# A change to a kernel

A Trainium2 kernel in raw Bass. Each change is traced through the code before it is run; then its result is given, and at the end why.

## The inputs

From the reference program:

~~~python
kernel_name = 'mk_seq_postln_d1_jaxref_r8_1c47c1'
_drawn_inputs = setup_inputs
def setup_inputs(seed: int=0):
    np.random.seed(seed)
    _w = jnp.asarray
    def _L0_attn_setup():
        import jax, jax.numpy as jnp
        import numpy as np
        NUM_HEADS = 16
        WINDOW_SIZE = 32
        key = jax.random.key(seed)
        ks = jax.random.split(key, 5)
        B, S, H = (2, 256, 128)
        scale = 0.02
        return {'x': jax.random.normal(ks[0], (B, S, H), dtype=jnp.float32), 'Wq': jax.random.normal(ks[1], (H, H), dtype=jnp.float32) * scale, 'bq': jnp.zeros((H,), dtype=jnp.float32), 'Wk': jax.random.normal(ks[2], (H, H), dtype=jnp.float32) * scale, 'bk': jnp.zeros((H,), dtype=jnp.float32), 'Wv': jax.random.normal(ks[3], (H, H), dtype=jnp.float32) * scale, 'bv': jnp.zeros((H,), dtype=jnp.float32), 'Wo': jax.random.normal(ks[4], (H, H), dtype=jnp.float32) * scale, 'bo': jnp.zeros((H,), dtype=jnp.float32)}
    _L0_attn_in = _L0_attn_setup()
    def _L0_ffn_setup():
        import jax, jax.numpy as jnp
        import numpy as np
        D = 128
        H = 512
        E = 8
        TOPK = 2
        CAP_F = 1.25
        key = jax.random.key(seed)
        ks = jax.random.split(key, 6)
        sc = 0.02
        return {'x': jax.random.normal(ks[0], (4, 256, D), jnp.float32), 'Wg': jax.random.normal(ks[1], (D, E), jnp.float32) * sc, 'bg': jnp.zeros((E,), jnp.float32), 'W1': jax.random.normal(ks[2], (E, D, H), jnp.float32) * sc, 'W2': jax.random.normal(ks[3], (E, D, H), jnp.float32) * sc, 'W3': jax.random.normal(ks[4], (E, H, D), jnp.float32) * sc}
    _L0_ffn_in = _L0_ffn_setup()
    _d = {'L0_attn_x': _L0_attn_in['x'], 'L0_attn_Wq': _L0_attn_in['Wq'], 'L0_attn_bq': _L0_attn_in['bq'], 'L0_attn_Wk': _L0_attn_in['Wk'], 'L0_attn_bk': _L0_attn_in['bk'], 'L0_attn_Wv': _L0_attn_in['Wv'], 'L0_attn_bv': _L0_attn_in['bv'], 'L0_attn_Wo': _L0_attn_in['Wo'], 'L0_attn_bo': _L0_attn_in['bo'], 'L0_ffn_Wg': _L0_ffn_in['Wg'], 'L0_ffn_bg': _L0_ffn_in['bg'], 'L0_ffn_W1': _L0_ffn_in['W1'], 'L0_ffn_W2': _L0_ffn_in['W2'], 'L0_ffn_W3': _L0_ffn_in['W3']}
    _x0 = _d['L0_attn_x']
    _d['L0_attn_x'] = jax.random.normal(jax.random.fold_in(jax.random.key(seed), 1), (4, 512, 128), dtype=_x0.dtype)
    del _x0
    return _d
def setup_inputs(seed=0):
    import zlib
    import numpy as np
    out = dict(_drawn_inputs(seed))
    spreads = {'L0_attn_bq': (0.0, 0.8),
     'L0_attn_bk': (0.0, 0.8),
     'L0_attn_bv': (0.0, 0.379),
     'L0_attn_bo': (0.0, 0.1),
     'L0_ffn_bg': (0.0, 0.8)}
    factors = {'L0_attn_Wq': 8.0,
     'L0_attn_Wk': 8.0,
     'L0_attn_Wv': 6.36,
     'L0_ffn_Wg': 8.0,
     'L0_ffn_W1': 8.0,
     'L0_ffn_W2': 8.0,
     'L0_ffn_W3': 8.0}
    for name, (base, spread) in spreads.items():
        noise = np.random.default_rng([zlib.crc32(name.encode()), seed]).standard_normal(out[name].shape)
        drawn = base * np.exp(spread * noise) if base else spread * noise
        out[name] = jnp.asarray(drawn.astype(out[name].dtype))
    for name, factor in factors.items():
        out[name] = (out[name] * factor).astype(out[name].dtype)
    return out
~~~

## The kernel

This version passes the check below. Parts that the changes do not touch are left out, as marked.

~~~python
from contextlib import ExitStack
import numpy as np
import concourse.bass as bass
from concourse import mybir
ALU = mybir.AluOpType
ACT = mybir.ActivationFunctionType
AX = mybir.AxisListType.X
F32 = mybir.dt.float32
F32R = mybir.dt.float32r
FP16 = mybir.dt.float16
BF16 = mybir.dt.bfloat16
I32 = mybir.dt.int32
P = 128
B, S, D = 4, 512, 128
T = B * S
NT = T // P
NH, HD = 16, 8
HG, NG = 4, 4
HALF = 16
QB, KW = 32, 64
UB = 8
UT = UB * QB
NU = T // UT
PAIRS = [(0, 2), (1, 3), (4, 6), (5, 7)]
SP = S + 2 * HALF
NTERM = 3
KR = NTERM * HG * HD
OC = 2 * HG * HD + 2
E, H, CAP = 8, 512, 320
HC = H // P
# ... lines 31 to 37 stand in the diff
SCALE = float(HD) ** -0.5
EPS = 1e-5
def constants():
# ... lines 41 to 50 left out
    half = np.zeros((P, 4 * P + QB + (S // QB) * KW), np.uint16)
# ... lines 52 to 58 left out
    for half in range(2):
        for i, pair in enumerate(PAIRS):
# ... lines 61 to 82 left out
def layer_kernel(nc, x, w_proj, b_rows, W1, W2, W3, c_half, c_aux, c_f32, c_disp, out):
    x_d = x.rearrange("b (t p) d -> b p t d", p=P)
    out_d = out.rearrange("b (t p) d -> b p t d", p=P)
    disp = nc.dram_tensor("dispatched", [E * CAP + 2 * T, ROW], F32).ap()
# ... lines 87 to 97 stand in the diff
            return ctx.enter_context(nc.semaphore(name))
        def sb(name, shape, dt, c=ctx):
            return c.enter_context(nc.sbuf_tensor(name, shape, dt))
        def ps(name, dt=F32):
            return ctx.enter_context(nc.psum_tensor(name, [P, 512], dt))
        w_hi = sb("w_hi", [P, E, 3 * H], F32R)
# ... lines 104 to 110 stand in the diff
        mv = sb("mv", [P, 4, 2], F32)
        vareps = sb("vareps", [P, 4], F32)
        rstd = sb("rstd", [P, 4], F32)
        mhalf = sb("mhalf", [P, 4], F32)
        shift = sb("shift", [P, 4], F32)
        actx = ExitStack()
        x_sb = sb("x_sb", [P, NT, D], F32, actx)
        xT_hi = sb("xT_hi", [P, 2, SP], FP16, actx)
        xT_lo = sb("xT_lo", [P, 2, SP], FP16, actx)
        wp_hi = sb("wp_hi", [P, 4, D], FP16, actx)
        wp_lo = sb("wp_lo", [P, 4, D], FP16, actx)
# ... lines 122 to 124 left out
        wg, bias = w_proj_sb[:, 4 * D:4 * D + E], w_proj_sb[:, 4 * D + E:4 * D + E + 3]
# ... lines 126 to 130 left out
        p32 = sb("p32", [P, 2, 512], F32, actx)
        p_hi = sb("p_hi", [P, 2, 512], FP16, actx)
        p_lo = sb("p_lo", [P, 2, 512], FP16, actx)
        o32 = sb("o32", [P, 2, NG * 64], F32, actx)
        o_hi = sb("o_hi", [P, 4, 2, P], FP16, actx)
        o_lo = sb("o_lo", [P, 4, 2, P], FP16, actx)
        rden = sb("rden", [P, NG, 2], F32, actx)
        rmask = sb("rmask", [P, NG, 2, HG], F32, actx)
        nmax = sb("nmax", [P, 2, UB * NG], F32, actx)
        nmax2 = sb("nmax2", [P, 2, UB * NG], BF16, actx)
        mT = sb("mT", [96, 2, P], BF16, actx)
        at_hi = sb("at_hi", [P, UT], FP16, actx)
        at_lo = sb("at_lo", [P, UT], FP16, actx)
        res = sb("res", [P, 2, D], F32, actx)
        x2T = sb("x2T", [P, S], F32, actx)
        half = sb("half", [P, 4 * P + QB + (S // QB) * KW], BF16, actx)
        identb, tri, onehot = half[:, 0:P], half[:, P:2 * P], half[0:QB, 2 * P:3 * P]
        merge = half[:, 3 * P:3 * P + QB].bitcast(FP16)
        mask = half[0:QB, 3 * P + QB:3 * P + QB + (S // QB) * KW].rearrange("j (b k) -> j b k", k=KW)
        aux = sb("aux", [96, 2, 4, NG, P], BF16, actx)
        ones = sb("ones", [P, P], BF16, actx)
# ... lines 152 to 157 left out
        label = sb("label", [P, TR, E], BF16, actx)
        seq = sb("seq", [P, TR, E], F32, actx)
        base = sb("base", [P, E], F32, actx)
        slot = sb("slot", [P, 2, TR], F32, actx)
        flat = sb("flat", [P, 2, TR], F32, actx)
        valid = sb("valid", [P, 2, TR], F32, actx)
# ... lines 164 to 170 stand in the diff
        xe = sb("xe", [P, 4, 3, ROW], F32, ectx)
        xeT_hi = sb("xeT_hi", [P, 2, CAP], F32R, ectx)
# ... lines 173 to 184 left out
        s_bank = [ps("s_bank0"), ps("s_bank1")]
        t_bank = [ps("t_bank0"), ps("t_bank1")]
        o_bank = [ps("o_bank0"), ps("o_bank1")]
        m_bank = [ps("m_bank0"), ps("m_bank1")]
        def mb(use):
            return m_bank[spare[use] % 2]
        def count(*use):
            return spare[use] + 1
        x_in = [sem(f"x_in{b}") for b in range(B)]
        wp_in, consts_in, aux_in, rows_in = map(sem, ("wp_in", "consts_in", "aux_in", "rows_in"))
        mT_rows, ret_rows = sem("mT_rows"), sem("ret_rows")
        zeroed, dram_set = sem("zeroed"), sem("dram_set")
        wp_split_hi, wp_split = sem("wp_split_hi"), sem("wp_split")
        spare_filled, spare_free = sem("spare_filled"), sem("spare_free")
# ... lines 199 to 202 left out
        qx_ve, qx_act, qx_gp = sem("qx_ve"), sem("qx_act"), sem("qx_gp")
        vx_hi_done = sem("vx_hi_done")
        s_filled, s_maxed = sem("s_filled"), sem("s_maxed")
        nmax_hi, nmax_split = sem("nmax_hi"), sem("nmax_split")
        t_filled, p32_done, p_hi_done, p_lo_done = map(sem, ("t_filled", "p32_done", "p_hi_done", "p_lo_done"))
        o_filled, o32_done, o_hi_done, o_lo_done = map(sem, ("o_filled", "o32_done", "o_hi_done", "o_lo_done"))
        at_hi_done = sem("at_hi_done")
        bo_added = sem("bo_added")
        var_done, rstd_done, x2_done, x2b_done = map(sem, ("var_done", "rstd_done", "x2_done", "x2b_done"))
        gap_done, egap_done, label_done = map(sem, ("gap_done", "egap_done", "label_done"))
        slot_done, index_done, rows_done, x2a_rows = map(sem, ("slot_done", "index_done", "rows_done", "x2a_rows"))
        sent = [sem(f"sent{i}") for i in range(len(GROUPS))]
        w_in = [sem(f"w_in{i}") for i in range(3)]
        w_hi_done, w_split = sem("w_hi_done"), sem("w_split")
# ... lines 217 to 226 left out
        def expand_wait(engine, u, half):
            engine.wait_ge(q3_in, 16 * NTERM * (u // 2 + 1))
            if u >= 2:
                engine.wait_ge(t_filled, 4 * (u - 2) + 2 * half + 2)
        def expand_aps(u, half, h):
            first = (u % 2) * UB + 4 * half
            src = q3[:, :, first * QB:(first + 4) * QB].rearrange("p g (b q) -> p g b q", q=QB)
            return src, qx[:, u % 2, :, 4 * half:4 * half + 4, h * QB:(h + 1) * QB]
# ... lines 235 to 238 left out
        def _(sp):
# ... lines 240 to 263 left out
            def w_load(n):
                e, part = divmod(n, 3)
                if n >= 3:
                    sp.wait_ge(w_split, n - 2)
                dst, src = w_raw[:, n % 3, :], (W1, W2, W3)[part][e]
                if part == 2:
                    dst, src = dst.rearrange("p (c d) -> p c d", c=HC), src.rearrange("(c p) d -> p c d", p=P)
                sp.dma_start(dst, src).then_inc(w_in[part], 16)
# ... lines 272 to 275 left out
            sp.dma_start(aux[:].rearrange("p a b c d -> p (a b c d)"), c_aux.bitcast(BF16)).then_inc(aux_in, 16)
            sp.dma_start(rows[:], b_rows.partition_broadcast(P)).then_inc(rows_in, 16)
            sp.dma_start(disp[0:E * CAP, :], c_disp).then_inc(dram_set, 16)
# ... lines 279 to 289 stand in the diff
                    parts_read(b, 0)
            for e in range(E):
                if e == 0:
                    for i, (_, n) in enumerate(GROUPS):
                        sp.wait_ge(sent[i], 16 * 2 * n)
# ... lines 295 to 308 left out
        def _(gp):
# ... lines 310 to 330 left out
            def w_split_third(n):
                e, part = divmod(n, 3)
                gp.wait_ge(w_in[part], 16 * (e + 1))
                cols = slice(part * H, (part + 1) * H)
                gp.wait_ge(w_hi_done, n + 1)
                gp.tensor_tensor(w_lo[:, e, cols], w_raw[:, n % 3, :], w_hi[:, e, cols].bitcast(F32),
                                 ALU.subtract).then_inc(w_split, 1)
            def o_low(n):
                j = n % 4
                gp.wait_ge(o_hi_done, n + 1)
                gp.tensor_tensor(o_lo[:, j].rearrange("p s (g c) -> p s g c", g=NG),
                                 o32[:, n % 2, :].rearrange("p (g s c) -> p s g c", g=NG, s=2),
                                 o_hi[:, j].rearrange("p s (g c) -> p s g c", g=NG),
                                 ALU.subtract).then_inc(o_lo_done, 1)
            steps = [1]
            def link(ins):
                steps[0] += 1
# ... lines 348 to 360 stand in the diff
                link(gp.tensor_scalar(f, pos[:, :, 0:n], -float(CAP), float(E * CAP), ALU.mult, ALU.add))
                link(gp.tensor_tensor(f, f, sl, ALU.add))
                link(gp.tensor_tensor(f, f, table(SM_FLAT), ALU.subtract))
# ... lines 364 to 371 stand in the diff
                gp.wait_ge(index_done, i + 1)
                gp.wait_ge(rows_done, i + 1)
# ... lines 374 to 384 stand in the diff
                gp.tensor_tensor(xb, xb, rows[:, 0:D].unsqueeze(1).to_broadcast([P, TR, D]), ALU.add).then_inc(bo_added, 1)
            expand(0, 0)
# ... lines 387 to 412 stand in the diff
                for j in range(3):
                    n = P if j < 2 else 64
                    gp.indirect_dma_start(
                        back, bass.IndirectOffsetOnAxis(ap=ret[0:n, e % 4, j:j + 1], axis=0),
                        ye[0:n, e % 2, j, :], None).then_inc(returned[e % 2], 16)
            for b in range(B + 1):
                if b < B:
                    gp.wait_ge(y_in[b], 32)
                    gp.tensor_tensor(y01[:, b, 0], y01[:, b, 0], y01[:, b, 1], ALU.add).then_inc(y_sum, 1)
# ... lines 422 to 429 left out
        def _(act):
            def o_high(n):
                act.wait_ge(o32_done, n + 1)
                if n % 4 == 0 and n >= 4:
                    act.wait_ge(spare_filled, count("AT", n // 4 - 1))
                act.activation(o_hi[:, n % 4].rearrange("p s (g c) -> p s g c", g=NG),
                               o32[:, n % 2, :].rearrange("p (g s c) -> p s g c", g=NG, s=2), ACT.Copy).then_inc(o_hi_done, 1)
            def prepare(what, i):
# ... lines 438 to 440 left out
                if what in "qk":
# ... lines 442 to 445 left out
                    act.activation(qk_hi[:, c, :], mb((what, i))[:, :], ACT.Identity,
                                   bias=bias[:, c:c + 1]).then_inc(qk_hi_done, 1)
                if what == "V":
                    act.wait_ge(spare_filled, count(what, i))
                    v = mb((what, i))[:, :].rearrange("p (a c) -> p a c", c=32)
                    act.activation(vx_hi[0:64, i % 2, :, 0:32], v[0:64], ACT.Copy).then_inc(vx_hi_done, 1)
                    act.activation(vx_hi[64:128, i % 2, :, 32:64], v[64:128], ACT.Copy).then_inc(vx_hi_done, 1)
            def expand(u, half):
                expand_wait(act, u, half)
                src, dst = expand_aps(u, half, 2)
                act.activation(dst, src, ACT.Copy, scale=small[0:KR, SM_ROW + 2:SM_ROW + 3]).then_inc(qx_act, 1)
            act.wait_ge(wp_in, 16)
            act.activation(wp_hi[:].rearrange("p a b -> p (a b)"), w_proj_sb[:, 0:4 * D], ACT.Copy).then_inc(wp_split_hi, 1)
            act.wait_ge(consts_in, 32)
            act.wait_ge(zeroed, 19)
            for what in ("xT", "q", "k"):
# ... lines 462 to 507 stand in the diff
            def expert_out(e):
                act.wait_ge(w3_done, HC * (e + 1))
                if e >= 2:
                    act.wait_ge(yb_filled, e - 1)
                act.activation(yT[:, e % 2, :], o_bank[e % 2][:, 0:CAP], ACT.Copy).then_inc(yT_done, 1)
# ... lines 513 to 537 left out
        def _(ve):
            steps = [0]
            def link(ins):
                steps[0] += 1
                ins.then_inc(chain, 1)
                ve.wait_ge(chain, steps[0])
# ... lines 544 to 564 left out
            def expand(u, half):
                expand_wait(ve, u, half)
                for h in range(2):
                    src, dst = expand_aps(u, half, h)
                    ve.tensor_scalar(dst, src, small[0:KR, SM_ROW + h:SM_ROW + h + 1], None, ALU.mult).then_inc(qx_ve, 1)
            def low_p(n):
                ve.wait_ge(p_hi_done, n + 1)
                if n >= 2:
                    ve.wait_ge(o_filled, n - 1)
                ve.tensor_tensor(p_lo[:, n % 2, :], p32[:, n % 2, :], p_hi[:, n % 2, :],
                                 ALU.subtract).then_inc(p_lo_done, 1)
            def normalise_first(n):
                ve.wait_ge(o_filled, n + 1)
                o = o_bank[n % 2][:, 0:NG * OC].rearrange("p (g c) -> p g c", g=NG)
                steps[0] += 1
                ve.reciprocal(rden[:], o[:, :, 64:66]).then_inc(chain, 1)
            def normalise(n):
                ve.wait_ge(chain, steps[0])
                o = o_bank[n % 2][:, 0:NG * OC].rearrange("p (g c) -> p g c", g=NG)
                link(ve.tensor_tensor(rmask[:], rden[:].unsqueeze(3).to_broadcast([P, NG, 2, HG]),
                                      small[:, SM_HEAD:SM_HEAD + HG].unsqueeze(1).unsqueeze(1).to_broadcast([P, NG, 2, HG]),
                                      ALU.mult))
                if n >= 2:
                    ve.wait_ge(o_lo_done, n - 1)
                ve.tensor_tensor(o32[:, n % 2, :].rearrange("p (g a c) -> p g a c", g=NG, a=8),
                                 o[:, :, 0:64].rearrange("p g (a c) -> p g a c", a=8),
                                 rmask[:].rearrange("p g s h -> p g (s h)").unsqueeze(3).to_broadcast([P, NG, 8, HD]),
                                 ALU.mult).then_inc(o32_done, 1)
            def route(i):
# ... lines 594 to 600 left out
                ve.tensor_tensor(g, mb(("LG", i))[:, 0:n * E].rearrange("p (t e) -> p t e", e=E),
                                 rows[:, D:D + E].unsqueeze(1).to_broadcast([P, n, E]), ALU.add).then_inc(spare_free, 1)
                ve.wait_ge(spare_free, count("LG", i))
                rev = small[:, SM_REV:SM_REV + E].unsqueeze(1).to_broadcast([P, n, E])
                for k in range(2):
# ... lines 606 to 610 left out
                    if k == 0:
                        link(ve.scalar_tensor_tensor(out=g, in0=pick[:, 0, 0:n], scalar=-3.0e38, in1=g,
                                                     op0=ALU.mult, op1=ALU.add))
                ve.tensor_tensor(label[:, 0:n], pick[:, 0, 0:n], pick[:, 1, 0:n], ALU.add).then_inc(label_done, 1)
# ... lines 615 to 621 stand in the diff
                link(ve.tensor_tensor(seq[:, 0:n], m[:, 0:n * E].rearrange("p (t e) -> p t e", e=E),
                                      base[:].unsqueeze(1).to_broadcast([P, n, E]), ALU.add))
                ve.tensor_tensor(base[:], m[:, TR * E:TR * E + E], base[:], ALU.add).then_inc(spare_free, 1)
# ... lines 625 to 631 left out
                ve.wait_ge(egap_done, i + 1)
                if i == 0:
                    ve.wait_ge(x2a_rows, 1)
                ve.wait_ge(x2b_done, i + 1)
                link(ve.tensor_scalar(wgt[:, 0, 0:n], egap[:, 0:n], 1.0, None, ALU.add))
                xa, xb = x2a[:, first:first + n, D], x2b[:, off:off + n, D]
                link(ve.reciprocal(xa, wgt[:, 0, 0:n]))
                ve.tensor_tensor(xb, xa, egap[:, 0:n], ALU.mult).then_inc(rows_done, 1)
            for what in ("xT", "q", "k"):
# ... lines 641 to 706 stand in the diff
                                 ALU.subtract).then_inc(xeT_split, 1)
                if e >= 4:
                    ve.wait_ge(returned[e % 2], 48 * ((e - 4) // 2 + 1))
                ve.wait_ge(xe_in[e % 4], 32 * (e // 4 + 1))
                ve.tensor_copy(ret[:, e % 4, 0:2], xe[:, e % 4, 0:2, D + 1]).then_inc(ret_done, 1)
                ve.tensor_copy(ret[0:64, e % 4, 2:3], xe[0:64, e % 4, 2, D + 1:D + 2]).then_inc(ret_done, 1)
# ... lines 713 to 750 left out
        def _(pe):
            def spare_bank(use):
                if spare[use] >= 2:
                    pe.wait_ge(spare_free, spare[use] - 1)
                return mb(use)
# ... lines 756 to 793 left out
            def output(n):
                u, j = divmod(n, 4)
                pe.wait_ge(p_lo_done, n + 1)
                if j == 0:
                    pe.wait_ge(spare_free, count("V", u))
                if n >= 2:
                    pe.wait_ge(o32_done, n - 1)
                for g in range(NG):
                    o = o_bank[n % 2][:, g * OC:(g + 1) * OC]
                    hi, lo = p_hi[:, n % 2, g * P:(g + 1) * P], p_lo[:, n % 2, g * P:(g + 1) * P]
                    pe.matmul(o, hi, vx_hi[:, u % 2, j * NG + g, :], start=True, stop=False)
                    pe.matmul(o, hi, vx_lo[:, u % 2, j * NG + g, :], start=False, stop=False)
                    mm = pe.matmul(o, lo, vx_hi[:, u % 2, j * NG + g, :], start=False, stop=True)
                mm.then_inc(o_filled, 1)
            def prepare(what, i):
# ... lines 809 to 813 left out
                if what in "qk":
# ... lines 815 to 821 left out
                    mm = pe.matmul(m[:, :], wp_lo[:, c, :], xh, start=False, stop=True)
                if what == "V":
                    for k, (first, _) in enumerate(PAIRS):
# ... lines 825 to 829 left out
                        mm = pe.matmul(o, xl, wp_hi[:, 2, :], start=False, stop=True)
                mm.then_inc(spare_filled, 1)
            pe.wait_ge(consts_in, 32)
# ... lines 833 to 895 stand in the diff
                    pe.wait_ge(spare_free, len(spare))
                if e >= 1:
                    pe.wait_ge(xeT_split, e)
                for j in range(3):
                    n = P if j < 2 else 64
                    mm = pe.transpose(m_bank[0][:, j * P:j * P + n], xe[0:n, e % 4, j, 0:D], f32c[0:n, 0:n])
                mm.then_inc(xeT_filled, 1)
            def up(m):
# ... lines 904 to 911 stand in the diff
                for bank, first in ((s_bank[m % 2], 0), (t_bank[m % 2], H)):
                    cols = slice(first + c * P, first + (c + 1) * P)
                    pe.matmul(bank[:, 0:CAP], w_hi[:, e, cols], xh, start=True, stop=False)
                    pe.matmul(bank[:, 0:CAP], w_hi[:, e, cols], xl, start=False, stop=False)
                    mm = pe.matmul(bank[:, 0:CAP], w_lo[:, e, cols], xh, start=False, stop=True)
                mm.then_inc(ab_filled, 1)
            def down(m):
# ... lines 919 to 922 left out
                cols = slice(2 * H + c * P, 2 * H + (c + 1) * P)
# ... lines 924 to 928 left out
            def expert_back(e):
# ... lines 930 to 932 left out
                for j in range(3):
                    n = P if j < 2 else 64
                    mm = pe.transpose(m_bank[1][0:n, j * D:(j + 1) * D], yT[:, e % 2, j * P:j * P + n], ident)
                mm.then_inc(yb_filled, 1)
            expert_in(0)
            for m in range(HC * E + LAG + 1):
# ... lines 939 to 941 left out
                    expert_in(m // HC + 1)
                if LAG <= m < HC * E + LAG:
# ... lines 944 to 972 stand in the diff
    from concourse.bass_utils import run_bass_kernel_spmd
    nc = bacc.Bacc("TRN2", target_bir_lowering=False, num_devices=1)
    biases = [np.asarray(v).reshape(D, 1) for v in (L0_attn_bq, L0_attn_bk, L0_attn_bv)]
# ... lines 976 to 991 left out
~~~

## The check

Each version is built for the chip and then run in the instruction-level simulator with its race detector on. The run must end, and the outputs must be finite and agree with the reference within bounds. A version can fail by a data race, a semaphore race, a deadlock, NaN or inf, wrong values, a read of memory that it has not written, or a refusal by the build. The simulator fills memory that was never written with NaN and refuses most reads of bytes that still belong to an earlier tile. The race detector takes semaphore waits and drains, with what follows from them, as order. Queue order serves between TensorE's matmuls and transposes, except in the row-tile case below; on another engine it does not order a compute instruction's write after an earlier compute instruction's read, whatever the distance. It also counts as data races, when nothing orders them, two engines on one PSUM bank and 32-partition quadrant, reads included; two matmuls from different row tiles of one tiling mode into one bank and quadrant; and two Pool instructions in which different Q7 cores both read or both write the same 16 partitions, the cores being counted from each operand's start partition. A wait on an engine's compute instruction covers its earlier compute instructions. Most reads of SBUF or PSUM bytes last written under another tensor's name are refused, padding included.

## Change 1, to the kernel above

~~~diff
--- before.py
+++ after.py
@@ -31,7 +31,10 @@
 ROW = D + 2
 TR = S // P
 GROUPS = [(0, 4), (4, 4), (8, 4), (12, 2), (14, 2)]
-ROUNDS = NU + 3
+SPU = 4
+LAG_K, LAG_O, LAG_H = 4, 5, 6
+STEPS = SPU * (NU + 3)
+RING = 8
 SM_HEAD, SM_ROW, SM_REV, SM_TOK, SM_DUMP, SM_FLAT, SM = 0, 4, 8, 16, 32, 64, 96
 LAG = 3
 BIG = -1.0e30
@@ -87,11 +90,8 @@
     back = nc.dram_tensor("returned", [2 * T + E * CAP, D], F32).ap()
     parts = nc.dram_tensor("qk_parts", [B, 2, 2, P, S], FP16).ap()
     order = [("xT", 0), ("q", 0), ("k", 0)]
-    for u in range(ROUNDS):
-        for j in range(4):
-            order += [use for use in after_step(u, j) if use[0] in PSUM_USES]
-        if u < NU:
-            order += [("mT", u)]
+    for s in range(STEPS):
+        order += [use for use in after_step(s) if use[0] in PSUM_USES]
     spare = {use: n for n, use in enumerate(order)}
     with ExitStack() as ctx:
         def sem(name):
@@ -104,7 +104,7 @@
         w_lo = sb("w_lo", [P, E, 3 * H], F32R)
         w_raw = sb("w_raw", [P, 3, H], F32)
         x2a = sb("x2a", [P, NT, ROW], F32)
-        x2b = sb("x2b", [P, TR, ROW], F32)
+        x2b = sb("x2b", [P, RING, ROW], F32)
         f32c = sb("f32c", [P, P + SM], F32)
         ident, small = f32c[:, 0:P], f32c[:, P:P + SM]
         stats = sb("stats", [P, 4, 6], F32)
@@ -164,7 +164,7 @@
         gap = sb("gap", [P, TR], F32, actx)
         egap = sb("egap", [P, TR], F32, actx)
         wgt = sb("wgt", [P, 2, TR], F32, actx)
-        index = sb("index", [P, 2, TR], I32, actx)
+        index = sb("index", [P, 2, RING], I32, actx)
         zero = sb("zero", [P, D], F32, actx)
         actx.close()
         ectx = ExitStack()
@@ -279,11 +279,10 @@
             sp.wait_ge(zeroed, 1)
             sp.dma_start(back[0:2 * T, :].rearrange("(p r) d -> p r d", p=P),
                          zero[:].unsqueeze(1).to_broadcast([P, 2 * T // P, D])).then_inc(dram_set, 16)
-            for u in range(NU):
-                for i in range(3):
-                    w_load(3 * u + i)
-                b = u // 2 + 1
-                if u % 2 == 0 and b < B:
+            for n in range(3 * E):
+                w_load(n)
+                if n % 4 == 2 and n // 4 + 1 < B:
+                    b = n // 4 + 1
                     parts_write(b, 0)
                     parts_write(b, 1)
                     parts_read(b, 1)
@@ -348,13 +347,12 @@
                 ins.then_inc(gp_chain, 1)
                 gp.wait_ge(gp_chain, steps[0])
             def expand(u, half):
-                if u < NU:
-                    expand_wait(gp, u, half)
-                    src, dst = expand_aps(u, half, 3)
-                    gp.tensor_scalar(dst, src, small[0:KR, SM_ROW + 3:SM_ROW + 4], 1.0, ALU.mult, ALU.mult).then_inc(qx_gp, 1)
-            def send(i):
+                expand_wait(gp, u, half)
+                src, dst = expand_aps(u, half, 3)
+                gp.tensor_scalar(dst, src, small[0:KR, SM_ROW + 3:SM_ROW + 4], 1.0, ALU.mult, ALU.mult).then_inc(qx_gp, 1)
+            def send_indices(i):
                 first, n = GROUPS[i]
-                off = first % TR
+                off = first % RING
                 f, v, sl, ix = flat[:, :, 0:n], valid[:, :, 0:n], slot[:, :, 0:n], index[:, :, off:off + n]
                 table = lambda at: small[:, at:at + 2 * NT].rearrange("p (k t) -> p k t", k=2)[:, :, first:first + n]
                 gp.wait_ge(slot_done, i + 1)
@@ -364,8 +362,8 @@
                 link(gp.tensor_scalar(v, sl, float(CAP), 1.0, ALU.is_le, ALU.mult))
                 link(gp.tensor_tensor(f, f, v, ALU.mult))
                 link(gp.tensor_tensor(f, f, table(SM_DUMP), ALU.add))
-                if i >= 1 and off == 0:
-                    gp.wait_ge(sent[i - 1], 16 * 2 * GROUPS[i - 1][1])
+                if first >= RING:
+                    gp.wait_ge(sent[first // TR - 2], 16 * 2 * TR)
                 link(gp.tensor_copy(ix, f))
                 gp.tensor_scalar(x2b[:, off:off + n, D + 1], small[:, SM_TOK + first:SM_TOK + first + n], float(T), 1.0,
                                  ALU.add, ALU.mult).then_inc(index_done, 1)
@@ -374,11 +372,12 @@
                 gp.wait_ge(x2b_done, i + 1)
                 if i == 0:
                     gp.wait_ge(dram_set, 32)
-                for t in range(n):
-                    for k in range(2):
-                        gp.indirect_dma_start(
-                            disp, bass.IndirectOffsetOnAxis(ap=index[:, k, off + t:off + t + 1], axis=0),
-                            x2a[:, first + t, :] if k == 0 else x2b[:, off + t, :], None).then_inc(sent[i], 16)
+            def send(i, t, k):
+                first = GROUPS[i][0]
+                off = first % RING + t
+                gp.indirect_dma_start(
+                    disp, bass.IndirectOffsetOnAxis(ap=index[:, k, off:off + 1], axis=0),
+                    x2a[:, first + t, :] if k == 0 else x2b[:, off, :], None).then_inc(sent[i], 16)
             def add_bias(b):
                 gp.wait_ge(spare_filled, count("xT", b))
                 xb = x_sb[:, b * TR:(b + 1) * TR, :]
@@ -387,26 +386,27 @@
             expand(0, 1)
             gp.wait_ge(rows_in, 16)
             add_bias(0)
-            for u in range(ROUNDS):
-                for j in range(4):
-                    if 1 <= u <= NU and j < 3:
-                        w_split_third(3 * (u - 1) + j)
-                    if 1 <= u <= NU and j >= 1:
-                        o_low(4 * (u - 1) + j - 1)
-                    if j == 2 and u + 1 < NU:
-                        expand(u + 1, 0)
-                    for what, i in after_step(u, j):
-                        if what == "WO":
-                            gp.wait_ge(var_done, i + 1)
-                            gp.tensor_tensor(rstd[:, 0:2], vareps[:, 0:2], mhalf[:, 0:2], ALU.pow).then_inc(rstd_done, 1)
-                        if what == "q":
-                            add_bias(i)
-                        if what == "RK":
-                            send(i)
-                if 1 <= u <= NU:
-                    o_low(4 * (u - 1) + 3)
-                if u + 1 < NU:
-                    expand(u + 1, 1)
+            to_send = []
+            for s in range(STEPS):
+                if 0 <= s - LAG_H < SPU * NU:
+                    o_low(s - LAG_H)
+                for what, i in after_step(s - 1):
+                    if what == "WO":
+                        gp.wait_ge(var_done, i + 1)
+                        gp.tensor_tensor(rstd[:, 0:2], vareps[:, 0:2], mhalf[:, 0:2], ALU.pow).then_inc(rstd_done, 1)
+                    if what == "q":
+                        add_bias(i)
+                    if what == "RK":
+                        send_indices(i)
+                        to_send += [(i, t, k) for t in range(GROUPS[i][1]) for k in range(2)]
+                if split_in(s) is not None:
+                    w_split_third(split_in(s))
+                if s < SPU * (NU - 1) and s % SPU >= 2:
+                    expand(s // SPU + 1, s % SPU - 2)
+                now = 1 if s < SPU * NU else 2 if s < STEPS - 5 else len(to_send)
+                for tile in to_send[:now]:
+                    send(*tile)
+                to_send = to_send[now:]
             for e in range(E):
                 gp.wait_ge(ye_done, 3 * (e + 1))
                 gp.wait_ge(ret_done, 2 * (e + 1))
@@ -462,46 +462,42 @@
                 prepare(what, 0)
             expand(0, 0)
             expand(0, 1)
-            for u in range(ROUNDS):
-                for j in range(4):
-                    if 1 <= u <= NU:
-                        n = 4 * (u - 1) + j
-                        act.wait_ge(t_filled, n + 1)
-                        if n >= 2:
-                            act.wait_ge(p_lo_done, n - 1)
-                            act.wait_ge(o_filled, n - 1)
-                        act.activation(p32[:, n % 2, :], t_bank[n % 2][:, :], ACT.Exp, scale=SCALE).then_inc(p32_done, 1)
-                        act.activation(p_hi[:, n % 2, :], t_bank[n % 2][:, :], ACT.Exp, scale=SCALE).then_inc(p_hi_done, 1)
-                        if j >= 1:
-                            o_high(n - 1)
-                        if j < 3:
-                            w = 3 * (u - 1) + j
-                            act.wait_ge(w_in[w % 3], 16 * (w // 3 + 1))
-                            act.activation(w_hi[:, w // 3, (w % 3) * H:(w % 3 + 1) * H], w_raw[:, w % 3, :],
-                                           ACT.Copy).then_inc(w_hi_done, 1)
-                    if j == 2 and u + 1 < NU:
-                        expand(u + 1, 0)
-                    for what, i in after_step(u, j):
-                        if what in ("xT", "q", "k", "V"):
-                            prepare(what, i)
-                        if what == "AT":
-                            act.wait_ge(spare_filled, count(what, i))
-                            act.activation(at_hi[:], mb((what, i))[:, 0:UT], ACT.Identity, bias=bias[:, 2:3]).then_inc(at_hi_done, 1)
-                        if what == "copy":
-                            first, n = GROUPS[i]
-                            off = first % TR
-                            act.wait_ge(x2_done, first + n)
-                            if i >= 1 and off == 0:
-                                act.wait_ge(sent[i - 1], 16 * 2 * GROUPS[i - 1][1])
-                            act.activation(x2b[:, off:off + n, 0:D], x2a[:, first:first + n, 0:D], ACT.Copy).then_inc(x2b_done, 1)
-                        if what == "LG":
-                            act.wait_ge(gap_done, i + 1)
-                            n = GROUPS[i][1]
-                            act.activation(egap[:, 0:n], gap[:, 0:n], ACT.Exp).then_inc(egap_done, 1)
-                if 1 <= u <= NU:
-                    o_high(4 * (u - 1) + 3)
-                if u + 1 < NU:
-                    expand(u + 1, 1)
+            for s in range(STEPS):
+                if 0 <= s - LAG_H < SPU * NU:
+                    o_high(s - LAG_H)
+                for what, i in after_step(s - 1):
+                    if what in ("xT", "q", "k", "V"):
+                        prepare(what, i)
+                    if what == "AT":
+                        act.wait_ge(spare_filled, count(what, i))
+                        act.activation(at_hi[:], mb((what, i))[:, 0:UT], ACT.Identity, bias=bias[:, 2:3]).then_inc(at_hi_done, 1)
+                    if what == "XT2":
+                        first, n = GROUPS[i]
+                        off = first % RING
+                        act.wait_ge(x2_done, first + n)
+                        if first >= RING:
+                            act.wait_ge(sent[first // TR - 2], 16 * 2 * TR)
+                        act.activation(x2b[:, off:off + n, 0:D], x2a[:, first:first + n, 0:D], ACT.Copy).then_inc(x2b_done, 1)
+                n = s - LAG_K
+                if 0 <= n < SPU * NU:
+                    act.wait_ge(t_filled, n + 1)
+                    if n >= 2:
+                        act.wait_ge(p_lo_done, n - 1)
+                        act.wait_ge(o_filled, n - 1)
+                    act.activation(p32[:, n % 2, :], t_bank[n % 2][:, :], ACT.Exp, scale=SCALE).then_inc(p32_done, 1)
+                    act.activation(p_hi[:, n % 2, :], t_bank[n % 2][:, :], ACT.Exp, scale=SCALE).then_inc(p_hi_done, 1)
+                if split_in(s) is not None:
+                    w = split_in(s)
+                    act.wait_ge(w_in[w % 3], 16 * (w // 3 + 1))
+                    act.activation(w_hi[:, w // 3, (w % 3) * H:(w % 3 + 1) * H], w_raw[:, w % 3, :],
+                                   ACT.Copy).then_inc(w_hi_done, 1)
+                if s < SPU * (NU - 1) and s % SPU >= 2:
+                    expand(s // SPU + 1, s % SPU - 2)
+                for what, i in after_step(s - 1):
+                    if what == "LG":
+                        act.wait_ge(gap_done, i + 1)
+                        n = GROUPS[i][1]
+                        act.activation(egap[:, 0:n], gap[:, 0:n], ACT.Exp).then_inc(egap_done, 1)
             def expert_in(e):
                 act.wait_ge(xeT_filled, e + 1)
                 act.activation(xeT_hi[:, e % 2, :], m_bank[0][:, 0:CAP], ACT.Copy).then_inc(xeT_hi_done, 1)
@@ -615,7 +611,7 @@
                 ve.tensor_tensor(gap[:, 0:n], top[:, 1, 0:n], top[:, 0, 0:n], ALU.subtract).then_inc(gap_done, 1)
             def place(i):
                 first, n = GROUPS[i]
-                off = first % TR
+                off = first % RING
                 w = tmp[:, 0:n]
                 ve.wait_ge(spare_filled, count("RK", i))
                 m = mb(("RK", i))
@@ -641,66 +637,60 @@
                 prepare(what, 0)
             expand(0, 0)
             expand(0, 1)
-            for u in range(ROUNDS):
-                for j in range(4):
-                    if u < NU:
-                        n = 4 * u + j
-                        ve.wait_ge(s_filled, n + 1)
-                        ve.tensor_reduce(nmax[:, u % 2, 8 * j:8 * j + 8], s_bank[n % 2][:, :].rearrange("p (a k) -> p a k", k=KW),
-                                         AX, ALU.max, negate=True).then_inc(s_maxed, 1)
-                    if 1 <= u <= NU:
-                        if j >= 1:
-                            normalise_first(4 * (u - 1) + j - 1)
-                        low_p(4 * (u - 1) + j)
-                        if j >= 1:
-                            normalise(4 * (u - 1) + j - 1)
-                    if j == 2 and u + 1 < NU:
-                        expand(u + 1, 0)
-                    for what, i in after_step(u, j):
-                        if what in ("xT", "q", "k", "V"):
-                            prepare(what, i)
-                        if what == "AT":
-                            ve.wait_ge(at_hi_done, i + 1)
-                            ve.scalar_tensor_tensor(out=at_lo[:], in0=mb((what, i))[:, 0:UT], scalar=bias[:, 2:3],
-                                                    in1=at_hi[:], op0=ALU.add, op1=ALU.subtract).then_inc(spare_free, 1)
-                        if what == "WO":
-                            ve.wait_ge(spare_filled, count(what, i))
-                            ve.wait_ge(bo_added, i // 2 + 1)
-                            ve.tensor_tensor(res[:], mb((what, i))[:, 0:UT].rearrange("p (t d) -> p t d", t=2),
-                                             x_sb[:, 2 * i:2 * i + 2, :], ALU.add).then_inc(spare_free, 1)
-                            ve.wait_ge(spare_free, count(what, i))
-                            for t in range(2):
-                                link(ve.bn_stats(stats[:, t, :], res[:, t, :]))
-                            for t in range(2):
-                                link(ve.bn_aggr(mv[:, t, :], stats[:, t, :]))
-                            ve.tensor_scalar(vareps[:, 0:2], mv[:, 0:2, 1], EPS, None, ALU.add).then_inc(var_done, 1)
-                        if what == "XT2":
-                            ve.wait_ge(spare_filled, count(what, i))
-                            cols = GROUPS[i][1] * P
-                            ve.tensor_copy(x2T[:, 0:cols], mb((what, i))[:, 0:cols]).then_inc(spare_free, 1)
-                        if what == "LG":
-                            route(i)
-                        if what == "RK":
-                            place(i)
-                        if what == "norm":
-                            ve.wait_ge(rstd_done, i + 1)
-                            for t in range(2):
-                                ve.tensor_scalar(x2a[:, 2 * i + t, 0:D], res[:, t, :], mv[:, t, 0:1], rstd[:, t:t + 1],
-                                                 ALU.subtract, ALU.mult).then_inc(x2_done, 1)
-                            ve.wait_ge(x2_done, 2 * i + 2)
+            for s in range(STEPS):
+                u, j = divmod(s, SPU)
                 if u < NU:
-                    ve.wait_ge(s_maxed, 4 * u + 4)
-                    ve.tensor_copy(nmax2[:, 0, :], nmax[:, u % 2, :]).then_inc(nmax_hi, 1)
-                    ve.wait_ge(nmax_hi, u + 1)
-                    ve.tensor_tensor(nmax2[:, 1, :], nmax[:, u % 2, :], nmax2[:, 0, :], ALU.subtract).then_inc(nmax_split, 1)
-                if 1 <= u <= NU:
-                    normalise_first(4 * (u - 1) + 3)
-                    normalise(4 * (u - 1) + 3)
-                if u + 1 < NU:
-                    expand(u + 1, 1)
-                if u < NU:
-                    ve.wait_ge(spare_filled, count("mT", u))
-                    ve.tensor_copy(mT[0:64, u % 2, :], mb(("mT", u))[0:64, 0:64].bitcast(BF16)).then_inc(spare_free, 1)
+                    ve.wait_ge(s_filled, s + 1)
+                    ve.tensor_reduce(nmax[:, u % 2, 8 * j:8 * j + 8], s_bank[s % 2][:, :].rearrange("p (a k) -> p a k", k=KW),
+                                     AX, ALU.max, negate=True).then_inc(s_maxed, 1)
+                    if j == SPU - 1:
+                        ve.wait_ge(s_maxed, s + 1)
+                        ve.tensor_copy(nmax2[:, 0, :], nmax[:, u % 2, :]).then_inc(nmax_hi, 1)
+                        ve.wait_ge(nmax_hi, u + 1)
+                        ve.tensor_tensor(nmax2[:, 1, :], nmax[:, u % 2, :], nmax2[:, 0, :], ALU.subtract).then_inc(nmax_split, 1)
+                for what, i in after_step(s - 1):
+                    if what in ("xT", "q", "k", "V"):
+                        prepare(what, i)
+                    if what == "mT":
+                        ve.wait_ge(spare_filled, count(what, i))
+                        ve.tensor_copy(mT[0:64, i % 2, :], mb((what, i))[0:64, 0:64].bitcast(BF16)).then_inc(spare_free, 1)
+                    if what == "AT":
+                        ve.wait_ge(at_hi_done, i + 1)
+                        ve.scalar_tensor_tensor(out=at_lo[:], in0=mb((what, i))[:, 0:UT], scalar=bias[:, 2:3],
+                                                in1=at_hi[:], op0=ALU.add, op1=ALU.subtract).then_inc(spare_free, 1)
+                    if what == "WO":
+                        ve.wait_ge(spare_filled, count(what, i))
+                        ve.wait_ge(bo_added, i // 2 + 1)
+                        ve.tensor_tensor(res[:], mb((what, i))[:, 0:UT].rearrange("p (t d) -> p t d", t=2),
+                                         x_sb[:, 2 * i:2 * i + 2, :], ALU.add).then_inc(spare_free, 1)
+                        ve.wait_ge(spare_free, count(what, i))
+                        for t in range(2):
+                            link(ve.bn_stats(stats[:, t, :], res[:, t, :]))
+                        for t in range(2):
+                            link(ve.bn_aggr(mv[:, t, :], stats[:, t, :]))
+                        ve.tensor_scalar(vareps[:, 0:2], mv[:, 0:2, 1], EPS, None, ALU.add).then_inc(var_done, 1)
+                    if what == "norm":
+                        ve.wait_ge(rstd_done, i + 1)
+                        for t in range(2):
+                            ve.tensor_scalar(x2a[:, 2 * i + t, 0:D], res[:, t, :], mv[:, t, 0:1], rstd[:, t:t + 1],
+                                             ALU.subtract, ALU.mult).then_inc(x2_done, 1)
+                    if what == "XT2":
+                        ve.wait_ge(spare_filled, count(what, i))
+                        cols = GROUPS[i][1] * P
+                        ve.tensor_copy(x2T[:, 0:cols], mb((what, i))[:, 0:cols]).then_inc(spare_free, 1)
+                if 0 <= s - LAG_O < SPU * NU:
+                    normalise_first(s - LAG_O)
+                if 0 <= s - LAG_K < SPU * NU:
+                    low_p(s - LAG_K)
+                if 0 <= s - LAG_O < SPU * NU:
+                    normalise(s - LAG_O)
+                if s < SPU * (NU - 1) and j >= 2:
+                    expand(u + 1, j - 2)
+                for what, i in after_step(s - 1):
+                    if what == "LG":
+                        route(i)
+                    if what == "RK":
+                        place(i)
             def expert_in(e):
                 ve.wait_ge(xeT_hi_done, e + 1)
                 ve.tensor_tensor(xeT_lo[:, e % 2, :], m_bank[0][:, 0:CAP], xeT_hi[:, e % 2, :].bitcast(F32),
@@ -833,63 +823,59 @@
             pe.wait_ge(zeroed, 19)
             for what in ("xT", "q", "k"):
                 prepare(what, 0)
-            for u in range(ROUNDS):
-                for j in range(4):
-                    if u < NU:
-                        scores_q(4 * u + j)
-                    if 1 <= u <= NU:
-                        if u == 1 and j == 0:
-                            pe.wait_ge(aux_in, 16)
-                            pe.wait_ge(mT_rows, 2)
-                        scores_k(4 * (u - 1) + j)
-                        if j >= 1:
-                            output(4 * (u - 1) + j - 1)
-                    for what, i in after_step(u, j):
-                        if what not in PSUM_USES:
-                            continue
-                        if what in ("xT", "q", "k", "V"):
-                            prepare(what, i)
-                            continue
-                        m = spare_bank((what, i))
-                        first, n = GROUPS[i] if what in ("XT2", "LG", "RK") else (0, 0)
-                        if what == "AT":
-                            pe.wait_ge(o_lo_done, 4 * i + 4)
-                            for k, pair in enumerate(PAIRS):
-                                for s, blk in enumerate(pair):
-                                    o = m[:, blk * QB:(blk + 1) * QB]
-                                    pe.matmul(o, o_hi[:, k, s, :], merge, start=True, stop=False)
-                                    mm = pe.matmul(o, o_lo[:, k, s, :], merge, start=False, stop=True)
-                        if what == "WO":
-                            pe.wait_ge(spare_free, count("AT", i))
-                            for t in range(2):
-                                o, ah, al = m[:, t * D:(t + 1) * D], at_hi[:, t * P:(t + 1) * P], at_lo[:, t * P:(t + 1) * P]
-                                pe.matmul(o, ah, wp_hi[:, 3, :], start=True, stop=False)
-                                pe.matmul(o, ah, wp_lo[:, 3, :], start=False, stop=False)
-                                mm = pe.matmul(o, al, wp_hi[:, 3, :], start=False, stop=True)
-                        if what == "XT2":
-                            pe.wait_ge(x2_done, first + n)
-                            for t in range(n):
-                                mm = pe.transpose(m[:, t * P:(t + 1) * P], x2a[:, first + t, 0:D], ident)
-                        if what == "LG":
-                            pe.wait_ge(spare_free, count("XT2", i))
-                            for t in range(n):
-                                mm = pe.matmul(m[:, t * E:(t + 1) * E], x2T[:, t * P:(t + 1) * P], wg, start=True, stop=True)
-                        if what == "RK":
-                            pe.wait_ge(label_done, i + 1)
-                            for t in range(n):
-                                o = m[:, t * E:(t + 1) * E]
-                                for s in range(t + 1):
-                                    pe.matmul(o, tri if s == t else ones[:], label[:, s, :], start=(s == 0), stop=(s == t))
-                            for t in range(n):
-                                mm = pe.matmul(m[:, TR * E:(TR + 1) * E], ones[:], label[:, t, :], start=(t == 0), stop=(t == n - 1))
-                        mm.then_inc(spare_filled, 1)
-                if 1 <= u <= NU:
-                    output(4 * (u - 1) + 3)
-                if u < NU:
-                    m = spare_bank(("mT", u))
-                    pe.wait_ge(nmax_split, u + 1)
-                    pe.transpose(m[0:64, 0:64].bitcast(BF16), nmax2[:].rearrange("p s c -> p (s c)"),
-                                 identb).then_inc(spare_filled, 1)
+            for s in range(STEPS):
+                if s < SPU * NU:
+                    scores_q(s)
+                if 0 <= s - LAG_K < SPU * NU:
+                    if s == LAG_K:
+                        pe.wait_ge(aux_in, 16)
+                        pe.wait_ge(mT_rows, 2)
+                    scores_k(s - LAG_K)
+                if 0 <= s - LAG_O < SPU * NU:
+                    output(s - LAG_O)
+                for what, i in after_step(s):
+                    if what not in PSUM_USES:
+                        continue
+                    if what in ("xT", "q", "k", "V"):
+                        prepare(what, i)
+                        continue
+                    m = spare_bank((what, i))
+                    first, n = GROUPS[i] if what in ("XT2", "LG", "RK") else (0, 0)
+                    if what == "mT":
+                        pe.wait_ge(nmax_split, i + 1)
+                        mm = pe.transpose(m[0:64, 0:64].bitcast(BF16), nmax2[:].rearrange("p s c -> p (s c)"), identb)
+                    if what == "AT":
+                        pe.wait_ge(o_lo_done, 4 * i + 4)
+                        for k, pair in enumerate(PAIRS):
+                            for half_, blk in enumerate(pair):
+                                o = m[:, blk * QB:(blk + 1) * QB]
+                                pe.matmul(o, o_hi[:, k, half_, :], merge, start=True, stop=False)
+                                mm = pe.matmul(o, o_lo[:, k, half_, :], merge, start=False, stop=True)
+                    if what == "WO":
+                        pe.wait_ge(spare_free, count("AT", i))
+                        for t in range(2):
+                            o, ah, al = m[:, t * D:(t + 1) * D], at_hi[:, t * P:(t + 1) * P], at_lo[:, t * P:(t + 1) * P]
+                            pe.matmul(o, ah, wp_hi[:, 3, :], start=True, stop=False)
+                            pe.matmul(o, ah, wp_lo[:, 3, :], start=False, stop=False)
+                            mm = pe.matmul(o, al, wp_hi[:, 3, :], start=False, stop=True)
+                    if what == "XT2":
+                        pe.wait_ge(x2_done, first + n)
+                        for t in range(n):
+                            mm = pe.transpose(m[:, t * P:(t + 1) * P], x2a[:, first + t, 0:D], ident)
+                    if what == "LG":
+                        pe.wait_ge(spare_free, count("XT2", i))
+                        for t in range(n):
+                            mm = pe.matmul(m[:, t * E:(t + 1) * E], x2T[:, t * P:(t + 1) * P], wg, start=True, stop=True)
+                    if what == "RK":
+                        pe.wait_ge(label_done, i + 1)
+                        for t in range(n):
+                            o = m[:, t * E:(t + 1) * E]
+                            for before in range(t + 1):
+                                pe.matmul(o, tri if before == t else ones[:], label[:, before, :],
+                                          start=(before == 0), stop=(before == t))
+                        for t in range(n):
+                            mm = pe.matmul(m[:, TR * E:(TR + 1) * E], ones[:], label[:, t, :], start=(t == 0), stop=(t == n - 1))
+                    mm.then_inc(spare_filled, 1)
             def expert_in(e):
                 pe.wait_ge(xe_in[e % 4], 32 * (e // 4 + 1))
                 if e == 0:
@@ -904,8 +890,7 @@
                 e, c = divmod(m, HC)
                 if c == 0:
                     pe.wait_ge(xeT_split, e + 1)
-                if m == 0:
-                    pe.wait_ge(w_split, 3 * E)
+                    pe.wait_ge(w_split, 3 * (e + 1))
                 if m >= 2:
                     pe.wait_ge(h_done, m - 1)
                 xh, xl = xeT_hi[:, e % 2, :], xeT_lo[:, e % 2, :]
@@ -944,29 +929,32 @@
                     down(m - LAG)
                 if m % HC == (HC + LAG) % HC and m >= HC + LAG:
                     expert_back((m - HC - LAG) // HC)
-PSUM_USES = ("xT", "q", "k", "V", "AT", "WO", "XT2", "LG", "RK")
-def after_step(u, j):
+PSUM_USES = ("xT", "q", "k", "V", "mT", "AT", "WO", "XT2", "LG", "RK")
+def after_step(s):
+    u, j = divmod(s, SPU)
     uses = []
-    if 0 <= u - 2 < NU:
-        if j == 1:
-            uses.append(("AT", u - 2))
-        if j == 2:
-            uses.append(("WO", u - 2))
+    if s < 0:
+        return uses
+    if u < NU and j == SPU - 1:
+        uses.append(("mT", u))
+    if 0 <= u - 2 < NU and j >= 1:
+        uses.append(("", "AT", "WO", "norm")[j:j + 1] + (u - 2,))
     if u < NU and j == 0:
         uses.append(("V", u))
     if u < NU and u % 2 == 0 and u // 2 + 1 < B and j >= 1:
         uses.append(("", "xT", "q", "k")[j:j + 1] + (u // 2 + 1,))
     for i, (first, n) in enumerate(GROUPS):
-        if first + n == 2 * (u - 3) + 2:
-            if j == 2:
-                uses.append(("LG", i))
-            if j == 3:
+        after = 4 if first < RING else 3
+        if first + n == 2 * (u - after) + 2:
+            if j < 2:
+                uses.append((("XT2", "LG")[j], i))
+            if j == (SPU - 1 if u < NU else 2):
                 uses.append(("RK", i))
-    if 0 <= u - 3 < NU and j == 0:
-        uses.append(("norm", u - 3))
-        uses += [(what, i) for i, (first, n) in enumerate(GROUPS) if first + n == 2 * (u - 3) + 2
-                 for what in ("copy", "XT2")]
     return uses
+def split_in(s):
+    if s >= SPU * (NU + 1):
+        return 2 * NU + s - SPU * (NU + 1)
+    return (s - SPU) // 2 if s > SPU and s % 2 else None
 def kernel(L0_attn_x, L0_attn_Wq, L0_attn_bq, L0_attn_Wk, L0_attn_bk, L0_attn_Wv, L0_attn_bv, L0_attn_Wo, L0_attn_bo,
            L0_ffn_Wg, L0_ffn_bg, L0_ffn_W1, L0_ffn_W2, L0_ffn_W3):
     import concourse.bacc as bacc
~~~

### Trace

1. Hunks in order.
- Constants: `SPU`, `LAG_K/O/H = 4, 5, 6`, `STEPS = 4*(8+3) = 44`, `RING = 8`.
- `order` now comes from `after_step(s)`, with mT inside it.
- `x2b` and `index` grow from 4 to 8 slots.
- SP: 24 weight loads, with the parts traffic after n = 2, 6, 10.
- Pool: `send` is split into `send_indices` and a `to_send` list.
- ACT, VE and PE loops run per step. The `x2_done` self-wait after norm goes.
- `up`: the `w_split` wait becomes per expert.
- `after_step` is rewritten and `split_in` is new.

2. Schedule by hand. V(u) is at s=4u, mT(u) at 4u+3, AT(i) at 4i+9, WO(i) at 4i+10, norm(i) at 4i+11. XT2/LG/RK are: group 0 at 20/21/23, group 1 at 28/29/31, group 2 at 32/33/34, group 3 at 36/37/38, group 4 at 40/41/42. VE, ACT and Pool act one step later, so the last is s=43. `after_step(43)` is empty and no use is lost.

3. Does the bank release order match `order`? VE walks the same list, postponing only LG and RK, and those are last in every list. For example, s=31 gives mT(7), norm(5), RK(1), and VE frees mT then RK. `spare_free` stays cumulative, and use N+2 waits for N+1 releases, which includes N. The expert start waits on `len(spare)`, and all uses are freed by VE step 43.

4. Is there a cycle around mT? VE step 4u+3 writes nmax2, PE transposes in that step, and VE step 4u+4 copies it. Before the copy VE waits for `scores_q(4u+4)`, which PE issues ahead of `scores_k(4u)`. nmax2 is rewritten only at 4u+7, after the `spare_filled` wait for mT(u). mT half u%2 was last read by scores_k(4(u-2)+3) at PE step 4u-1, before the transpose that VE waits for. The wait inside `scores_k` is in left-out lines.

5. Softmax pipeline, n=10. scores_k at 14, the exponentials and `low_p` at 14, output and `normalise` at 15, `o_high`/`o_low` at 16. ACT for n waits `o_filled >= n-1`, which is output(n-2) at step n+3. Output(n) waits `o32_done >= n-1`, from VE step n+3. `normalise(n)` waits `o_lo_done >= n-1`, which is o_low(n-2) at step n+4. All point backwards. AT(i) needs o_low(4i+3), at Pool step 4i+9, whose `o_high` opens ACT step 4i+9 and whose normalise is at 4i+8. `o_high(4i+4)` at 4i+10 waits for AT(i), issued at 4i+9. These close.

6. V buffers. V(u) writes half u%2 after `spare_filled`. Output(4(u-2)+3) is at PE step 4u and stands ahead of `after_step(4u)`, so the wait on V's matmul covers that reader.

7. The removed `ve.wait_ge(x2_done, 2 * i + 2)`: does res get rewritten unordered? norm(i-1) reads `res`, `mv` and `rstd` at VE step 4i+8, and WO(i) writes `res` at 4i+11. Queue order on VE does not cover write after read. But in step 4i+8, after norm, `normalise` issues a rmask `link`, whose chain wait covers the earlier norm. The last case is norm(6) at step 36, where normalise(31) still runs, before WO(7) at 39. Pool's next rstd write waits on a later `var_done`. PE and ACT readers of x2a wait on `x2_done` themselves.

8. Ring. Groups 0 to 4 use slots 0-3, 4-7, 0-3, 4-5, 6-7. The waits are `sent[8//4-2]=sent[0]`, `sent[12//4-2]=sent[1]`, `sent[14//4-2]=sent[1]`, each 128 = 8 DMAs times 16, the full total of that semaphore. ACT waits before columns 0:D, VE reaches column D through `x2b_done`, and Pool waits before index and column D+1.

9. Are those sends issued before their waits? Pool queues 8 at s=24 and sends one per step, 24 to 31. ACT waits for them at 33 and Pool at 35. Group 1 is queued at 32 and goes two per step, 32 to 35. ACT waits at 37 and Pool at 39. Group 2's eight are queued at 35; two go at each of 36, 37 and 38, and the remainder at 39. Group 4 is queued at 43, where `now = len(to_send)` drains it. No tile is left over. Before each send, `index_done`, `rows_done` and `x2b_done` are waited on in `send_indices`.

10. `slot`, `egap`, `gap`, `label`, `x2T` are single. Route and place alternate: 22/24, 30/32, 34/35, 38/39, 42/43. egap(i) is written after `gap_done` i+1, behind place(i-1). label(i+1) follows place(i), which waited for RK(i). x2T(i+1) follows route(i); its LG wait is left out, but place(i) waits for RK(i), a later PE instruction. Does Pool finish reading slot(3) before place(4) at 43? That wait would be in left-out lines. In the old order rstd for norm(7) also came ahead of send(3), so the passing check needed an order there too. That order is inferred, not seen.

11. Weights. `split_in` gives 0..15 at s=5,7,..,35 and 16..23 at 36..43, all 24 once. Load n waits `w_split >= n-2`, so slot n%3 is free. The parts for batch 2 stand behind load 6, which needs split 3 at s=11. q and k of batch 2 are at 10 and 11, and expand(4,0) wants them at 14. Batch 3 stands behind load 10, which needs split 7 at s=19, and expand(6,0) is at 22. Split 7's load 7 follows the batch 2 parts, which need nothing later than about step 12. No cycle shows. The waits inside `parts_read` are left out.

12. Expand. Half 1 of unit u at step 4(u-1)+3 waits `t_filled >= 4(u-2)+4`, which is scores_k in the same PE step and needs no expand of that step. Half 0 waits for scores_k one step earlier. The last is expand(7,1) at 27.

13. Relaxed `w_split, 3 * (e + 1)`: it covers thirds 3e..3e+2, the ones expert e reads, and W3's too. w_raw, w_hi and w_lo are outside `actx`, so no expert buffer aliases them. xe does alias attention memory. SP waits for every `sent`, whose last DMA follows `rows_done` 5, `index_done` 5 and `x2b_done` 5, hence the last VE, PE and ACT attention accesses.

14. Space: x2b grows 2080 bytes and index 32 bytes per partition. The total cannot be formed from the printed lines, and the growth is small. No operand changes engine or memory kind.

15. Weighing: no fault was followed to an end. The riskiest new access is the ring rewrite of x2b and index while scatters are spread over steps, closed by `sent[first // TR - 2], 16 * 2 * TR`. Next is the dropped norm self-wait, closed by the chain wait in `normalise`. What remains is left-out waits in `parts_read`, `place` and `scores_k`, and the space total. The forecast is a pass.

Verdict before the run: it passes the check (chance of passing: 82 in 100).

### Result

The version passed the check.

## Why change 1 passed

A near version deadlocked:

~~~text
DeadlockException: Deadlock detected!
simulate(): machine quiescent with 14 timeline(s) still parked — deadlock:
  Core 0: ACT waits for PL, PL waits for ACT.
  Core 0: ACT is stuck at I-1163 (Activation, kernel.py:480): sent1 (Sem152) is 96 and must be >= 128. PL I-534 (DMACopy, kernel.py:378) would add 16, but comes 2 instructions after I-531, where PL is stuck; 1 more instruction would add to it.
  Core 0: PL is stuck at I-531 (TensorTensor, kernel.py:335): w_hi_done (Sem159) is 17 and must be >= 18. ACT I-1165 (Activation,
~~~

From that version to this one:

~~~diff
--- before.py
+++ after.py
@@ -404,5 +404,5 @@
                 if s < SPU * (NU - 1) and s % SPU >= 2:
                     expand(s // SPU + 1, s % SPU - 2)
-                now = 1 if s < SPU * (NU + 1) else 2 if s < STEPS - 5 else len(to_send)
+                now = 1 if s < SPU * NU else 2 if s < STEPS - 5 else len(to_send)
                 for tile in to_send[:now]:
                     send(*tile)
~~~

The fragile place is ACT step 37, group 3's `XT2` turn. There `act.wait_ge(sent[first // TR - 2], 16 * 2 * TR)` wants all eight scatters of group 1 (128), and it stands ahead of that step's `w_hi` copy. Pool's step 37 runs `w_split_third(17)` before its own sends, so it needs `w_hi_done` 18 from the very ACT step that is waiting. Group 1's sends must therefore be issued by Pool step 36.

Its tiles are queued at Pool step 32. With `now = 1 if s < SPU * NU else 2 if s < STEPS - 5 else len(to_send)`, two go at each of steps 32 to 35, eight in all, and those steps need no ACT work past step 35.

In the near version the bound was `SPU * (NU + 1)` = 36. One tile went at each of 32 to 35 and two at 36, six in all: 6 × 16 = 96. That is the message's `sent1` "is 96 and must be >= 128", with PL I-534 and one more DMA still behind I-531. I-531 waits for `w_hi_done` 18 at 17, and ACT I-1165 sits behind I-1163.

The deciding rule comes from the code and the message: each queue stops at its own wait, so an increment placed behind that wait cannot satisfy it.

On a chip. No chip run of this version is shown, and a pass in the simulator leaves that open.

The trace in hindsight. The forecast was right. Step 9 decided it: group 1 goes "two per step, 32 to 35" and "ACT waits at 37", which recounts to eight sends, 128. It did not spell out the Pool side of the loop, `w_split_third(17)` waiting for `w_hi_done` 18, but finishing the sends by step 35 closes it. The result settles the doubts for this check only: the space total in step 14, and the left-out waits behind steps 4 (`scores_k`), 10 (`slot` against `place(4)`) and 11 (`parts_read`). Step 10's claim that the passing check needed an order on `slot` was a guess from the old sequence, marked as inferred there.

To carry over. When sends are metered out over pipeline steps, count how many have been issued before the step in which another engine waits for their full total, and check whether the sender first waits in that same step for something the waiting engine issues later.
